# A change to a kernel

A Trainium2 kernel in Tile for eight cores. Each change is traced through the code before it is run; then its result is given, and at the end why.

## The inputs

From the reference program:

~~~python
kernel_name = 'mk_conv_preact_d2_conv_nhwc96_bfefe8'
~~~

The reference program's inputs, by name, type and shape, before any split over the cores:

~~~text
x: bfloat16 [8, 64, 64, 96]
L0_conv_in_proj_w: bfloat16 [384, 96]
L0_conv_conv_w: bfloat16 [192, 1, 3, 3]
L0_conv_conv_b: bfloat16 [192]
L0_conv_x_proj_w: bfloat16 [4, 38, 192]
L0_conv_dt_proj_w: bfloat16 [4, 192, 6]
L0_conv_dt_proj_b: bfloat16 [4, 192]
L0_conv_A_logs: bfloat16 [768, 16]
L0_conv_Ds: bfloat16 [768]
L0_conv_ln_g: bfloat16 [192]
L0_conv_ln_b: bfloat16 [192]
L0_conv_out_proj_w: bfloat16 [96, 192]
L1_conv_W1: bfloat16 [384, 96]
L1_conv_b1: bfloat16 [384]
L1_conv_W2: bfloat16 [96, 384]
L1_conv_b2: bfloat16 [96]
L1_conv_coef: bfloat16 [384, 3]
~~~

## The kernel

This version passes the check below.

~~~python
import numpy as np
import ml_dtypes
import concourse.bass as bass
from concourse import mybir
from concourse.libnrt import PhysicalAddress, get_dma_mask_from_physical, logical_to_physical_core_id
BF = mybir.dt.bfloat16
F32 = mybir.dt.float32
A = mybir.AluOpType
AF = mybir.ActivationFunctionType
PSUM = bass.MemoryType.PSUM
def input_shard_spec():
    return {"x": (("core_a", "core_b", "hbm"), None, None, None)}
def _resample():
    n = 128
    r = np.ones(n)
    r[33:96] = 0.0
    up = np.zeros((n, 64))
    for j in range(64):
        z = np.zeros(n)
        z[2 * j] = 1.0
        up[:, j] = np.fft.ifft(np.fft.fft(z) * 2 * r).real
    r[32] = 0.5
    r[96] = 0.5
    dn = np.zeros((64, n))
    for j in range(n):
        z = np.zeros(n)
        z[j] = 1.0
        dn[:, j] = np.fft.ifft(np.fft.fft(z) * r).real[::2]
    return up, dn
def _consts():
    up, dn = _resample()
    c = np.zeros((128, 840), np.float32)
    c[:, 0:128] = np.eye(128)
    c[0:64, 128:256] = up.T
    c[64:128, 128:256] = up.T
    c[:, 256:320] = dn.T
    m = -np.ones((128, 192), np.float32)
    m[np.arange(128), np.arange(128)] += 192
    c[:, 320:512] = m
    c[:, 512:576] = m[:, 128:192]
    m = -np.ones((128, 192), np.float32)
    m[np.arange(64), 128 + np.arange(64)] += 192
    m[64 + np.arange(64), 128 + np.arange(64)] += 192
    c[:, 576:768] = m
    c[:, 768:832] = m[:, 128:192]
    c[np.arange(128), 832 + np.arange(128) // 64 * 4 + np.arange(128) % 4] = 1.0
    g = np.zeros((96, 96), np.float32)
    for i in range(96):
        for j in range(96):
            if i // 3 == j // 3:
                g[i, j] = 1.0 / 3.0
    return c.astype(ml_dtypes.bfloat16), g
def kernel(tc, ins, outs):
    nc = tc.nc
    V, S, G, T = nc.vector, nc.scalar, nc.gpsimd, nc.tensor
    cnp, gnp = _consts()
    cd = nc.inline_tensor(cnp, name="kconst")
    gd = nc.inline_tensor(gnp, name="kgroup")
    x = ins["x"]
    out = outs[0]
    bc_d = [[nc.dram_tensor("bc_scratch%d%d" % (k, h), (2, 38, 1024), BF) for h in range(2)] for k in range(4)]
    dg_d = [nc.dram_tensor("diag_scratch%d" % i, (16, 128, 1024), BF) for i in range(2)]
    cb_d = nc.dram_tensor("cb_scratch", (4, 2048), BF)
    HL = 2048
    def small(pool, src, shape, name, rearr=None, f32=True, eng=None):
        t = pool.tile(shape, BF, name=name + "_b")
        (eng or nc.sync).dma_start(out=t[:], in_=src)
        if not f32:
            return t
        t2 = pool.tile(shape, F32, name=name)
        G.tensor_copy(t2[:], t[:])
        return t2
    with tc.tile_pool(name="res", bufs=1) as res:
        wcm = tc.tile_pool(name="w", bufs=1)
        wp = wcm.__enter__()
        xv = x.rearrange("b h w c -> (b h w) c")
        pcm = tc.tile_pool(name="pro", bufs=1)
        pp = pcm.__enter__()
        K = res.tile([128, 840], BF, name="K")
        x_sb = pp.tile([128, 32, 96], BF, name="x_sb")
        xpix = xv.rearrange("(p j) c -> p j c", p=128)
        win = pp.tile([128, 3, 96], BF, name="win")
        wr = pp.tile([128, 96], BF, name="wr")
        wi = ins["L0_conv_in_proj_w"]
        cw_m = wp.tile([128, 9], BF, name="cw_m")
        cw_r = wp.tile([128, 9], BF, name="cw_r")
        cwv = ins["L0_conv_conv_w"].rearrange("d a h w -> d (a h w)")
        nc.sync.dma_start(out=x_sb[:, 0:16, :], in_=xpix[:, 0:16, :])
        nc.scalar.dma_start(out=K[:, 0:128], in_=cd[:, 0:128])
        nc.scalar.dma_start(out=x_sb[:, 16:32, :], in_=xpix[:, 16:32, :])
        nc.sync.dma_start(out=win[:], in_=wi.rearrange("(j p) c -> p j c", p=128))
        nc.scalar.dma_start(out=cw_m[:], in_=cwv[0:128])
        nc.sync.dma_start(out=wr[0:64], in_=wi[128:192])
        nc.scalar.dma_start(out=cw_r[0:64], in_=cwv[128:192])
        nc.sync.dma_start(out=wr[64:128], in_=wi[128:192])
        nc.scalar.dma_start(out=cw_r[64:128], in_=cwv[128:192])
        ident = K[:, 0:128]
        UT = K[:, 128:256]
        DT = K[:, 256:320]
        Cm = K[:, 320:576]
        Cr = K[:, 576:832]
        G96 = res.tile([96, 96], F32, name="G96")
        nc.sync.dma_start(out=G96[:], in_=gd[:, :])
        nc.gpsimd.dma_start(out=K[:, 128:840], in_=cd[:, 128:840])
        sel8 = K[:, 832:840]
        ones = res.tile([128, 128], BF, name="ones")
        V.memset(ones[:], 1.0)
        sz_m = res.tile([128, 4096], BF, name="sz_m")
        sz_r = res.tile([128, 4096], BF, name="sz_r")
        Ym = res.tile([128, 4096], BF, name="Ym")
        Uw = res.tile([128, 4096], BF, name="Uw")
        Yr = Uw
        WG = res.tile([128, 4, 96], BF, name="WG")
        G.memset(WG[:], 0.0)
        W1T = res.tile([96, 384], BF, name="W1T")
        W2T = res.tile([128, 3, 96], BF, name="W2T")
        W1n = res.tile([128, 3, 96], BF, name="W1n")
        cb = wp.tile([128, 2], BF, name="cb_b")
        ln = wp.tile([128, 4], BF, name="ln_b")
        dtb_b = wp.tile([128, 6], BF, name="dtb_b")
        Dt_b = wp.tile([128, 6], BF, name="Dt_b")
        Al_b = wp.tile([128, 6, 16], BF, name="Al_b")
        cbv = ins["L0_conv_conv_b"].rearrange("(d o) -> d o", o=1)
        gv = ins["L0_conv_ln_g"].rearrange("(d o) -> d o", o=1)
        bv = ins["L0_conv_ln_b"].rearrange("(d o) -> d o", o=1)
        dbv = ins["L0_conv_dt_proj_b"].rearrange("k d -> d k")
        Dv = ins["L0_conv_Ds"].rearrange("(k d) -> d k", k=4)
        Av = ins["L0_conv_A_logs"].rearrange("(k d) n -> d k n", k=4)
        dwv = ins["L0_conv_dt_proj_w"].rearrange("k d r -> d k r")
        xp = pp.tile([38, 4, 192], BF, name="xp")
        dw = pp.tile([128, 6, 12], BF, name="dw")
        wo = pp.tile([96, 192], BF, name="wo")
        w2 = pp.tile([96, 384], BF, name="w2")
        V.memset(ln[:], 0.0)
        V.memset(dw[:], 0.0)
        sy, sc, gp = nc.sync, nc.scalar, nc.gpsimd
        sc.dma_start(out=cb[:, 0:1], in_=cbv[0:128])
        sy.dma_start(out=cb[0:64, 1:2], in_=cbv[128:192])
        sy.dma_start(out=cb[64:128, 1:2], in_=cbv[128:192])
        sy.dma_start(out=xp[:], in_=ins["L0_conv_x_proj_w"].rearrange("k c d -> c k d"))
        for o in range(2):
            sy.dma_start(out=Al_b[64 * o:64 * o + 64, 4:6, :], in_=Av[128:192, o:4:2, :])
        gp.dma_start(out=Al_b[:, 0:4, :], in_=Av[0:128])
        gp.dma_start(out=dw[:, 0:4, 0:6], in_=dwv[0:128])
        for o in range(2):
            sy.dma_start(out=dw[64 * o:64 * o + 64, 4:6, 6 * o:6 * o + 6], in_=dwv[128:192, o:4:2, :])
        with nc.allow_non_contiguous_dma(reason="tiny vectors"):
            for (dst, v) in ((dtb_b, dbv), (Dt_b, Dv)):
                gp.dma_start(out=dst[:, 0:4], in_=v[0:128])
                for o in range(2):
                    sy.dma_start(out=dst[64 * o:64 * o + 64, 4:6], in_=v[128:192, o:4:2])
        gp.dma_start(out=wo[:], in_=ins["L0_conv_out_proj_w"][:, :])
        gp.dma_start(out=W1n[:], in_=ins["L1_conv_W1"].rearrange("(j p) c -> p j c", p=128))
        gp.dma_start(out=w2[:], in_=ins["L1_conv_W2"][:, :])
        sy.dma_start(out=ln[:, 0:1], in_=gv[0:128])
        sy.dma_start(out=ln[0:64, 1:2], in_=gv[128:192])
        sy.dma_start(out=ln[:, 2:3], in_=bv[0:128])
        sy.dma_start(out=ln[0:64, 3:4], in_=bv[128:192])
        cbf = wp.tile([128, 2], F32, name="cbf")
        V.tensor_copy(cbf[:], cb[:])
        lnf = res.tile([128, 4], F32, name="lnf")
        V.tensor_copy(lnf[:], ln[:])
        dtb = wp.tile([128, 6], F32, name="dtb")
        V.tensor_copy(dtb[:], dtb_b[:])
        Dtf = wp.tile([128, 6], F32, name="Dtf")
        V.tensor_copy(Dtf[:], Dt_b[:])
        An = wp.tile([128, 96], F32, name="An")
        S.activation(An[:], Al_b[:].rearrange("p t n -> p (t n)"), AF.Exp)
        V.tensor_scalar(An[:], An[:], -1.0, None, A.mult)
        cwf_m = wp.tile([128, 9], F32, name="cwf_m")
        V.tensor_copy(cwf_m[:], cw_m[:])
        cwf_r = wp.tile([128, 9], F32, name="cwf_r")
        V.tensor_copy(cwf_r[:], cw_r[:])
        DD = wp.tile([128, 6, 128], BF, name="DD")
        for t in range(6):
            V.tensor_scalar(DD[:, t, :], ident, Dtf[:, t:t + 1], None, A.mult)
        Un = wp.tile([128, 4096], BF, name="Un")
        Yx = Un
        Ux = wp.tile([128, 4096], BF, name="Ux")
        XPT_m = wp.tile([128, 4, 38], BF, name="XPT_m")
        XPT_r = wp.tile([128, 4, 38], BF, name="XPT_r")
        G.memset(XPT_r[:], 0.0)
        G.memset(Ux[64:128], 0.0)
        dtT = wp.tile([12, 6, 128], BF, name="dtT")
        with tc.tile_pool(name="psP", bufs=8, space=PSUM) as psP:
            def pst(shape, dt=F32):
                return psP.tile(shape, dt, tag="p", name="pst")
            xT = pp.tile([96, 4096], BF, name="xT")
            xn = pp.tile([96, 66, 66], BF, name="xn")
            G.memset(xn[:], 0.0)
            st = pp.tile([96, 8, 6], F32, name="st")
            zt = pp.tile([128, 1024], BF, name="zt")
            G.memset(zt[:], 0.0)
            for i in range(2):
                nc.sync.dma_start(out=dg_d[i][:, :, :].rearrange("n p f -> p n f"), in_=zt[:].unsqueeze(1).broadcast_to([128, 16, 1024]))
            for g in range(4):
                pt = pst([96, 8, 128], BF)
                for j in range(8):
                    T.transpose(pt[:, j, :], x_sb[:, g * 8 + j, :], ident)
                S.copy(xT[:].rearrange("c (p j) -> c j p", j=32)[:, g * 8:g * 8 + 8, :], pt[:])
                for m in range(2):
                    V.bn_stats(st[:, 2 * g + m, :], pt[:, 4 * m:4 * m + 4, :].rearrange("c j p -> c (j p)"))
            mv = pp.tile([96, 2], F32, name="mv")
            V.bn_aggr(mv[:], st[:].rearrange("p a b -> p (a b)"))
            eps5 = wp.tile([128, 1], F32, name="eps5")
            V.memset(eps5[:], 1e-5)
            def group_stats(mv, pool, psget, nm):
                e2 = pool.tile([96, 2], F32, name=nm + "e2")
                V.tensor_copy(e2[:, 0:1], mv[:, 0:1])
                V.tensor_tensor(e2[:, 1:2], mv[:, 0:1], mv[:, 0:1], A.mult)
                V.tensor_tensor(e2[:, 1:2], e2[:, 1:2], mv[:, 1:2], A.add)
                pg = psget([96, 2])
                T.matmul(pg[:], lhsT=G96[:], rhs=e2[:], start=True, stop=True)
                gm = pool.tile([96, 4], F32, name=nm + "gm")
                V.tensor_copy(gm[:, 0:2], pg[:])
                V.tensor_tensor(gm[:, 2:3], gm[:, 0:1], gm[:, 0:1], A.mult)
                V.tensor_tensor(gm[:, 1:2], gm[:, 1:2], gm[:, 2:3], A.subtract)
                V.tensor_scalar(gm[:, 1:2], gm[:, 1:2], 1e-5, None, A.add)
                S.activation(gm[:, 3:4], gm[:, 1:2], AF.Sqrt)
                rs = pool.tile([96, 1], F32, name=nm + "rs")
                V.reciprocal(rs[:], gm[:, 3:4])
                return gm, rs
            gm, rs1 = group_stats(mv, pp, lambda s: pst(s), "g1")
            V.tensor_scalar(xn[:, 1:65, 1:65], xT[:].rearrange("p (h w) -> p h w", h=64), gm[:, 0:1], rs1[:, 0:1], A.subtract, A.mult)
            wt_nm = pp.tile([128, 9, 96], BF, name="wt_nm")
            wt_nr = pp.tile([128, 9, 96], BF, name="wt_nr")
            for t in range(9):
                V.tensor_scalar(wt_nm[:, t, :], win[:, 0, :], cwf_m[:, t:t + 1], None, A.mult)
                V.tensor_scalar(wt_nr[:, t, :], wr[:], cwf_r[:, t:t + 1], None, A.mult)
            wT_m = pp.tile([96, 9, 128], BF, name="wT_m")
            wT_r = pp.tile([96, 9, 128], BF, name="wT_r")
            for src, dst in ((wt_nm, wT_m), (wt_nr, wT_r)):
                for lo, hi in ((0, 8), (8, 9)):
                    pt = pst([96, 1024], BF)
                    for t in range(lo, hi):
                        T.transpose(pt[:, (t - lo) * 128:(t - lo + 1) * 128], src[:, t, :], ident)
                    S.copy(dst[:, lo:hi, :].rearrange("p a b -> p (a b)"), pt[:, 0:(hi - lo) * 128])
            wzT = pp.tile([96, 256], BF, name="wzT")
            pt = pst([96, 256], BF)
            T.transpose(pt[:, 0:128], win[:, 1, :], ident)
            T.transpose(pt[:, 128:256], win[:, 2, :], ident)
            V.tensor_copy(wzT[:, 0:192], pt[:, 64:256])
            V.tensor_copy(wzT[:, 192:256], pt[:, 192:256])
            pt = pst([128, 8, 38], BF)
            for i, k in enumerate((0, 2, 1, 3)):
                T.transpose(pt[:, i, :], xp[:, k, 0:128], ident[0:38, 0:38])
                T.transpose(pt[0:64, 4 + i, :], xp[:, k, 128:192], ident[0:38, 0:38])
            V.tensor_copy(XPT_m[:], pt[:, 0:4, :])
            V.tensor_copy(XPT_r[0:64], pt[0:64, 4:8, :])
            pt = pst([12, 6, 128], BF)
            for k in range(6):
                T.transpose(pt[:, k, :], dw[:, k, :], ident)
            V.tensor_copy(dtT[:], pt[:])
            pt = pst([128, 2, 96], BF)
            T.transpose(pt[:, 0, :], wo[:, 0:128], ident[0:96, 0:96])
            T.transpose(pt[0:64, 1, :], wo[:, 128:192], ident[0:96, 0:96])
            for m in range(2):
                V.tensor_scalar(WG[:, 2 * m, :], pt[:, 0, :], lnf[:, 2 * m:2 * m + 1], None, A.mult)
                V.tensor_scalar(WG[0:64, 2 * m + 1, :], pt[0:64, 1, :], lnf[0:64, 2 * m + 1:2 * m + 2], None, A.mult)
            pt = pst([96, 384], BF)
            for j in range(3):
                T.transpose(pt[:, j * 128:(j + 1) * 128], W1n[:, j, :], ident)
            V.tensor_copy(W1T[:], pt[:])
            pt = pst([128, 3, 96], BF)
            for j in range(3):
                T.transpose(pt[:, j, :], w2[:, j * 128:(j + 1) * 128], ident[0:96, 0:96])
            V.tensor_copy(W2T[:], pt[:])
            def nat8(ap, i):
                return ap.rearrange("p (t h w) -> p h w t", t=2, w=32)[:, 8 * i:8 * i + 8]
            def scatter(q, g):
                if q["mixed"]:
                    return
                base = dg_d[q["i"] % 2][g]
                dst = bass.AP(tensor=base.tensor, offset=base.offset, ap=[[1025, 128], [128, 8]])
                src = bc_d[q["k"]][q["c"]][1 - q["f"], 6 + g:7 + g, :].rearrange("o (b r) -> (o r) b", r=128)
                with nc.allow_non_contiguous_dma(reason="diagonals"):
                    nc.sync.dma_start(out=dst, in_=src)
            xd = pp.tile([76, 2, 4096], BF, name="xd")
            for i in range(8):
                sl = slice(i * 512, (i + 1) * 512)
                for m, wt in enumerate((wT_m, wT_r)):
                    pc = pst([128, 512])
                    for t in range(9):
                        dy, dx = t // 3, t % 3
                        T.matmul(pc[:], lhsT=wt[:, t, :], rhs=xn[:, 8 * i + dy:8 * i + dy + 8, dx:dx + 64], start=(t == 0), stop=(t == 8))
                    if m == 0:
                        S.activation(nat8(Un[:], i), pc[:].rearrange("p (h w t) -> p h w t", w=32, t=2), AF.Silu, bias=cbf[:, 0:1])
                    else:
                        S.activation(nat8(Ux[0:64], i), pc[0:64, :].rearrange("p (h w t) -> p h w t", w=32, t=2), AF.Silu, bias=cbf[0:64, 1:2])
                        ov = Ux[64:128, :].rearrange("p (t w h) -> p h t w", t=2, h=32)[:, 4 * i:4 * i + 4]
                        S.activation(ov, pc[64:128, :].rearrange("p (h t w) -> p h t w", t=2, w=64), AF.Silu, bias=cbf[64:128, 1:2])
                for m in range(2):
                    pc = pst([128, 512])
                    T.matmul(pc[:], lhsT=wzT[:, m * 128:m * 128 + 128], rhs=xn[:, 8 * i + 1:8 * i + 9, 1:65], start=True, stop=True)
                    S.activation((sz_m if m == 0 else sz_r)[:, sl], pc[:], AF.Silu)
                for m in range(2):
                    G.tensor_copy(Uw[:].rearrange("p (a w u h) -> p u h a w", a=2, w=32, u=2)[:, m, 4 * i:4 * i + 4],
                                  Un[:].rearrange("p (u h a w) -> p u h a w", u=2, a=2, w=32)[:, m, 4 * i:4 * i + 4])
                for m in range(2):
                    pc = pst([76, 512])
                    for (W_, U_, pn, fl) in ((XPT_m, Un, 128, True), (XPT_r, Ux, 128, False)):
                        rhs = U_[0:pn, :].rearrange("p (t i) -> p t i", t=2)[:, :, 256 * i:256 * i + 256] if m == 0 else nat8(U_[0:pn, :], i)
                        T.matmul(pc[:], lhsT=W_[0:pn, 2 * m:2 * m + 2, :].rearrange("p a b -> p (a b)"), rhs=rhs, start=fl, stop=not fl)
                    if m == 0:
                        V.tensor_copy(xd[:, 0, :].rearrange("p (t i) -> p t i", t=2)[:, :, 256 * i:256 * i + 256], pc[:].rearrange("p (t i) -> p t i", t=2))
                    else:
                        V.tensor_copy(xd[:, 1, :].rearrange("p (t w h) -> p h t w", t=2, h=32)[:, 4 * i:4 * i + 4], pc[:].rearrange("p (h t w) -> p h t w", t=2, w=64))
                def put(eng, k, h):
                    hs = slice(h * 1024, h * 1024 + 1024)
                    eng.dma_start(out=bc_d[k][h][:, :, :].rearrange("t r i -> r t i"), in_=xd[38 * (k // 2):38 * (k // 2) + 38, k % 2, :].rearrange("p (t i) -> p t i", t=2)[:, :, hs])
                if i == 3:
                    put(nc.sync, 0, 0)
                    put(nc.sync, 2, 0)
                    for n in range(16):
                        scatter(dict(i=0, k=0, c=0, f=0, mixed=False), n)
            put(nc.sync, 0, 1)
            put(nc.sync, 2, 1)
            for k in (1, 3):
                for h in range(2):
                    put(nc.sync, k, h)
        pcm.__exit__(None, None, None)
        HW2 = HL // 2
        def ym_w(t, w0, nw):
            return Ym[:].rearrange("p (u h t w) -> p t w u h", u=2, t=2, w=32)[:, t, w0 // 2:(w0 + nw) // 2]
        chunks = []
        for (t, k) in [(0, 0), (2, 2), (1, 1), (3, 3), (4, 0), (5, 2)]:
            back = k >= 2
            for ci, c in enumerate((1, 0) if back else (0, 1)):
                chunks.append(dict(i=len(chunks), t=t, k=k, back=back, c=c, ci=ci, mixed=t >= 4, U=Ux if t >= 4 else (Un if k % 2 == 0 else Uw)))
        zc = wp.tile([128, 2], BF, name="zc")
        V.memset(zc[:], 0.0)
        with tc.tile_pool(name="lp", bufs=2) as lp, tc.tile_pool(name="l3", bufs=3) as l3, \
                tc.tile_pool(name="l1", bufs=1) as l1, tc.tile_pool(name="l2", bufs=2) as l2, tc.tile_pool(name="l4", bufs=4) as l4, \
                tc.tile_pool(name="psA", bufs=2, space=PSUM) as psA, tc.tile_pool(name="psY", bufs=1, space=PSUM) as psY:
            def prep_load(q):
                t, k, c = q["t"], q["k"], q["c"]
                q["cs"] = cs = slice(c * HW2, (c + 1) * HW2)
                nj = 2 if q["mixed"] else 1
                w = 128 // nj
                q["dts"] = d_ = l1.tile([128, 2, HW2], BF, tag="dts", name="dts")
                for j in range(nj):
                    nc.sync.dma_start(out=d_[6 * j:6 * j + 6], in_=bc_d[k + j][c][:, 0:6, :].rearrange("t r i -> r t i"))
                if q["ci"] == 0:
                    q["hst"] = lp.tile([128, 16], BF, tag="hst", name="hst")
            def cb_load(q):
                k, cs = q["k"], q["cs"]
                nj = 2 if q["mixed"] else 1
                w = 128 // nj
                q["cbd"] = cbd = l1.tile([128, HW2], BF, tag="cbd", name="cbd")
                for j in range(nj):
                    nc.sync.dma_start(out=cbd[w * j:w * j + w, :], in_=cb_d[k + j:k + j + 1, cs].broadcast_to([w, HW2]))
            def cb_mul(q):
                V.tensor_tensor(q["cbd"][:], q["cbd"][:], q["du"][:, q["f"], :], A.mult)
            def prep(q, p):
                t, cs = q["t"], q["cs"]
                kk = 12 if q["mixed"] else 6
                if "dl" not in q:
                    q["dl"] = lp.tile([128, 2, HW2], F32, tag="dl", name="dl")
                    q["du"] = lp.tile([128, 2, HW2], BF, tag="du", name="du")
                    q["Uv"] = q["U"][:].rearrange("p (t i) -> p t i", t=2)[:, :, cs]
                pd = psA.tile([128, HW2], F32, tag="S", name="pd")
                for i in range(2):
                    sl = slice(i * 512, (i + 1) * 512)
                    T.matmul(pd[:, sl], lhsT=dtT[0:kk, t, :], rhs=q["dts"][0:kk, p, sl], start=True, stop=True)
                S.activation(q["dl"][:, p, :], pd[:], AF.Softplus, bias=dtb[:, t:t + 1])
                S.copy(q["du"][:, p, :], q["dl"][:, p, :])
            def prep2(q):
                q["d2"] = lp.tile([128, HW2], F32, tag="d2", name="d2")
                V.tensor_tensor(q["du"][:], q["du"][:], q["Uv"], A.mult)
                (G if q["mixed"] else V).tensor_tensor(q["d2"][:], q["dl"][:, 0, :], q["dl"][:, 1, :], A.add)
            def transpose_du(q):
                if q["mixed"]:
                    return
                q["duT"] = lp.tile([128, 8, 128], BF, tag="duT", name="duT")
                pt = psA.tile([128, HW2], F32, tag="S", name="pt")
                for m in range(8):
                    T.matmul(pt[:, m * 128:(m + 1) * 128], lhsT=q["du"][:, 1 - q["f"], m * 128:(m + 1) * 128], rhs=ident, start=True, stop=True)
                S.copy(q["duT"][:], pt[:].rearrange("p (a b) -> p a b", a=8))
            def bcast(dst, q, r, par):
                nj = 2 if q["mixed"] else 1
                w = 128 // nj
                for j in range(nj):
                    nc.sync.dma_start(out=dst[w * j:w * j + w], in_=bc_d[q["k"] + j][q["c"]][par, r:r + 2, :].rearrange("(o r) i -> o r i", o=1).broadcast_to([w, 2, HW2]))
            def two(name, pool=l2):
                return pool.tile([128, 2, HW2], BF, tag=name, name=name)
            def ldB(pr):
                pr["B"] = two("Bb")
                bcast(pr["B"], pr["q"], 6 + pr["n"], pr["q"]["f"])
            def ldD(pr, mixed):
                q, n = pr["q"], pr["n"]
                if q["mixed"] != mixed:
                    return
                pr["D"] = two("D")
                if mixed:
                    bcast(pr["D"], q, 6 + n, 1 - q["f"])
                else:
                    nc.sync.dma_start(out=pr["D"][:], in_=dg_d[q["i"] % 2][n:n + 2].rearrange("n p f -> p n f"))
            def ldCf(pr):
                pr["Cf"] = two("Cf")
                bcast(pr["Cf"], pr["q"], 22 + pr["n"], pr["q"]["f"])
            def ldCs(pr):
                pr["Cs"] = two("Cs")
                bcast(pr["Cs"], pr["q"], 22 + pr["n"], 1 - pr["q"]["f"])
            def asc(st):
                i = st["q"]["t"] * 16 + st["n"]
                return An[:, i:i + 1]
            def expa(st):
                pr = st["pr"]
                if st["m"] == 0:
                    pr["a"] = l2.tile([128, 2, 2, HW2], BF, tag="a", name="a")
                S.activation(pr["a"][:, st["m"]], st["q"]["dl"][:], AF.Exp, scale=asc(st))
            def expa2(st):
                st["a2"] = l3.tile([128, HW2], F32, tag="a2", name="a2")
                S.activation(st["a2"][:], st["q"]["d2"][:], AF.Exp, scale=asc(st))
            def rows2(ap):
                return ap.unsqueeze(1).broadcast_to([128, 2, HW2])
            def mulb(pr):
                q = pr["q"]
                pr["b"] = two("b")
                V.tensor_tensor(pr["b"][:], rows2(q["du"][:, q["f"], :]), pr["B"][:], A.mult)
                if q["mixed"]:
                    pr["bs"] = two("bs")
                    V.tensor_tensor(pr["bs"][:], rows2(q["du"][:, 1 - q["f"], :]), pr["D"][:], A.mult)
            def mule(pr):
                s_ = 1 - pr["q"]["f"]
                (V if pr["i"] == 0 else G).tensor_tensor(pr["b"][:], pr["a"][:, :, s_, :], pr["b"][:], A.mult)
            def pool_w(pr):
                return pr["q"]["mixed"] and pr["n"] in (4, 10)
            def mulw(pr):
                f = pr["q"]["f"]
                pr["w"] = l3.tile([128, 2, HW2], BF, tag="w", name="w")
                ms = slice(0, 1) if pool_w(pr) else slice(0, 2)
                V.tensor_tensor(pr["w"][:, ms], pr["a"][:, ms, f, :], pr["Cf"][:, ms], A.mult)
            def mulw_pool(pr):
                if pool_w(pr):
                    G.tensor_tensor(pr["w"][:, 1], pr["a"][:, 1, pr["q"]["f"], :], pr["Cf"][:, 1], A.mult)
            def pairsum(st):
                pr, q, o = st["pr"], st["q"], st["m"]
                st["S"] = psA.tile([128, HW2], F32, tag="S", name="ps")
                if not q["mixed"]:
                    for m in range(8):
                        sl = slice(m * 128, (m + 1) * 128)
                        T.matmul(st["S"][:, sl], lhsT=q["duT"][:, m, :], rhs=pr["D"][:, o, sl], start=(m % 4 == 0), stop=False)
                for (src, fl) in ((pr.get("bs"), True), (pr["b"], False)):
                    if src is None:
                        continue
                    for i in range(2):
                        sl = slice(i * 512, (i + 1) * 512)
                        T.matmul(st["S"][:, sl], lhsT=ident, rhs=src[:, o, sl], start=fl, stop=not fl)
            def carry_in(pr):
                q, n = pr["q"], pr["n"]
                pr["h"] = l3.tile([128, 2, HW2 + 2], BF, tag="h", name="h")
                c0 = HW2 + 1 if q["back"] else 0
                S.copy(pr["h"][:, :, c0], zc[:, 0:2] if q["ci"] == 0 else q["hst"][:, n:n + 2])
            def carry_out(pr):
                q = pr["q"]
                if q["ci"] == 0:
                    c0 = 1 if q["back"] else HW2
                    S.copy(q["hst"][:, pr["n"]:pr["n"] + 2], pr["h"][:, :, c0])
            def scan(st):
                q = st["q"]
                init = 0.0 if q["ci"] == 0 else q["hst"][:, st["n"]:st["n"] + 1]
                hm, a2, ps = st["pr"]["h"][:, st["m"], 1:HW2 + 1], st["a2"], st["S"]
                if not q["back"]:
                    V.tensor_tensor_scan(hm, a2[:], ps[:], init, A.mult, A.add)
                else:
                    V.tensor_tensor_scan(hm[:, ::-1], a2[:, ::-1], ps[:, ::-1], init, A.mult, A.add)
            def mulz(pr):
                hp = pr["h"][:, :, 2:HW2 + 2] if pr["q"]["back"] else pr["h"][:, :, 0:HW2]
                V.tensor_tensor(pr["w"][:], pr["w"][:], hp, A.mult)
            def mulv(pr):
                pr["v"] = two("v")
                (V if pr["i"] == NP - 1 else G).tensor_tensor(pr["v"][:], pr["h"][:, :, 1:HW2 + 1], pr["Cs"][:], A.mult)
            def ysum(pr, key):
                q, n = pr["q"], pr["n"]
                p = q["f"] if key == "w" else 1 - q["f"]
                if "y" not in q:
                    q["y"] = psY.tile([128, 2, HW2], F32, tag="y", name="y")
                for o in range(2):
                    for i in range(2):
                        sl = slice(i * 512, (i + 1) * 512)
                        T.matmul(q["y"][:, p, sl], lhsT=ident, rhs=pr[key][:, o, sl], start=(n + o == 0), stop=(n + o == 15))
            def extras(q):
                t, c, f, cs, y = q["t"], q["c"], q["f"], q["cs"], q["y"]
                w0 = c * 32
                for p in range(2):
                    for i in range(2):
                        sl = slice(i * 512, (i + 1) * 512)
                        gs = slice(c * HW2 + i * 512, c * HW2 + (i + 1) * 512)
                        acc = [(DD[:, t, :], q["Uv"][:, p, sl])]
                        if p == f:
                            acc.append((ident, q["cbd"][:, sl]))
                        if t == 2:
                            acc.append((ident, Ym[:].rearrange("p (t i) -> p t i", t=2)[:, p, gs]))
                        elif t in (1, 3):
                            acc.append((ident, ym_w(p, w0 + 16 * i, 16)))
                        elif t == 5:
                            acc.append((ident, Yx[:].rearrange("p (t i) -> p t i", t=2)[:, p, gs]))
                        for l_, r_ in acc:
                            T.matmul(y[:, p, sl], lhsT=l_, rhs=r_, start=False, stop=False)
            def finish(q):
                t, c, f, cs, y = q["t"], q["c"], q["f"], q["cs"], q["y"]
                w0 = c * 32
                for p in (f, 1 - f):
                    if t in (0, 2):
                        S.copy(Ym[:].rearrange("p (t i) -> p t i", t=2)[:, p, cs], y[:, p, :])
                    elif t in (1, 3):
                        S.copy(ym_w(p, w0, 32), y[:, p, :].rearrange("p (w u h) -> p w u h", u=2, h=32))
                    elif t == 4:
                        S.copy(Yx[:].rearrange("p (t i) -> p t i", t=2)[:, p, cs], y[:, p, :])
                    else:
                        S.copy(Yr[0:64].rearrange("p (t i) -> p t i", t=2)[:, p, cs], y[0:64, p, :])
                        o = Yr[64:128].rearrange("p (u h t w) -> p t w u h", u=2, t=2, w=32)[:, p, w0 // 2:w0 // 2 + 16]
                        i_ = y[64:128, p, :].rearrange("p (w u h) -> p w u h", u=2, h=32)
                        if q is chunks[-1]:
                            V.tensor_copy(o, i_)
                        else:
                            S.copy(o, i_)
            BC = [two("bs")[:, 0].rearrange("p (k c) -> p k c", k=4) for m in range(2)]
            def cb_ld(k):
                for m in range(2):
                    for h in range(2):
                        nc.sync.dma_start(out=BC[m][64 * h:64 * h + 64, k, :], in_=bc_d[k][h][k // 2, 6 + 16 * m:22 + 16 * m, :].rearrange("n (b c) -> (n b) c", c=256))
            def cb_all():
                V.tensor_tensor(BC[0], BC[0], BC[1], A.mult)
                pc = psA.tile([128, HW2], F32, tag="S", name="pc")
                for i in range(2):
                    T.matmul(pc[0:8, i * 512:(i + 1) * 512], lhsT=sel8, rhs=BC[0][:, 2 * i:2 * i + 2, :].rearrange("p a b -> p (a b)"), start=True, stop=True)
                cbr = BC[1][0:8]
                S.copy(cbr, pc[0:8, :].rearrange("p (a b) -> p a b", a=4))
                nc.sync.dma_start(out=cb_d[:, :].rearrange("k (b c) -> b k c", c=256), in_=cbr)
            pairs = [dict(q=q, n=2 * p) for q in chunks for p in range(8)]
            NP = len(pairs)
            for i, pr in enumerate(pairs):
                pr["i"] = i
                pr["st"] = [dict(pr=pr, q=pr["q"], m=m, n=pr["n"] + m) for m in range(2)]
            def at(fn, i, *a):
                if 0 <= i < NP:
                    fn(pairs[i], *a)
            def at1(fn, i, m):
                if 0 <= i < NP:
                    fn(pairs[i]["st"][m])
            E_ = mybir.EngineType
            with tc.manual_schedule(engines={E_.Activation, E_.DVE, E_.Pool, E_.PE, E_.SP}):
                for q in chunks:
                    q["f"] = 1 if q["back"] else 0
                for q in chunks:
                    if q["ci"] == 1:
                        q["hst"] = None
                q = chunks[0]
                prep_load(q)
                at(ldB, 0)
                at(ldD, 0, False)
                for p in (1 - q["f"], q["f"]):
                    prep(q, p)
                prep2(q)
                for P in range(-2, NP + 2):
                    ci, p = divmod(P, 8)
                    q = chunks[ci] if 0 <= ci < len(chunks) else None
                    nq = chunks[ci + 1] if 0 <= ci < len(chunks) - 1 else None
                    at(ldB, P + 3)
                    at(ldCf, P + 2)
                    at(ldCs, P)
                    at(ldD, P + 2, False)
                    at(ldD, P + 3, True)
                    if P >= 0 and nq is not None:
                        if p == 0:
                            if nq["ci"] == 1:
                                nq["hst"] = q["hst"]
                            prep_load(nq)
                        scatter(nq, 2 * p)
                        scatter(nq, 2 * p + 1)
                    if q is not None and p == 4:
                        cb_load(q)
                    if 1 <= P < 3:
                        cb_ld(2 * P - 2)
                        cb_ld(2 * P - 1)
                    at(ysum, P - 2, "v")
                    if P >= 9 and p == 1:
                        finish(chunks[ci - 1])
                    at(ysum, P - 1, "w")
                    if q is not None and p == 6:
                        extras(q)
                    at(carry_out, P - 1)
                    at1(expa2, P + 1, 0)
                    at1(expa, P + 2, 0)
                    at1(expa, P + 2, 1)
                    if P == -2:
                        transpose_du(chunks[0])
                    if P == 3:
                        cb_all()
                    if nq is not None:
                        if p == 2:
                            prep(nq, 1 - nq["f"])
                        if p == 4:
                            prep(nq, nq["f"])
                        if p == 6:
                            transpose_du(nq)
                    at1(expa2, P + 1, 1)
                    at(carry_in, P + 1)
                    at1(scan, P, 0)
                    at(mulw, P + 1)
                    at1(scan, P, 1)
                    at(mulz, P)
                    at(mulb, P + 2)
                    if nq is not None and p == 5:
                        prep2(nq)
                    if q is not None and p == 5:
                        cb_mul(q)
                    at(mule, P + 1)
                    at(mulw_pool, P + 1)
                    at(mulv, P - 1)
                    at1(pairsum, P + 1, 0)
                    at1(pairsum, P + 1, 1)
        wcm.__exit__(None, None, None)
        with tc.tile_pool(name="t1", bufs=1) as tp, \
                tc.tile_pool(name="psT", bufs=7, space=PSUM) as psT, tc.tile_pool(name="psG", bufs=1, space=PSUM) as psG:
            def ps(shape):
                return psT.tile(shape, F32, tag="t", name="ps")
            x1 = tp.tile([128, 97, 64], BF, name="x1")
            x_w = tp.tile([64, 64, 96], BF, tag="xF", name="x_w")
            nc.sync.dma_start(out=x_w[:], in_=x.rearrange("b h w c -> (b w) h c"))
            coef_b = tp.tile([128, 3, 3], BF, name="coef_b")
            nc.scalar.dma_start(out=coef_b[:], in_=ins["L1_conv_coef"].rearrange("(j p) k -> p j k", p=128))
            b1_b = tp.tile([128, 3], BF, name="b1_b")
            with nc.allow_non_contiguous_dma(reason="tiny vectors"):
                nc.sync.dma_start(out=b1_b[:], in_=ins["L1_conv_b1"].rearrange("(j p) -> p j", p=128))
            b2bc = tp.tile([97, 96], BF, name="b2bc")
            nc.scalar.dma_start(out=b2bc[96:97], in_=ins["L1_conv_b2"].rearrange("(o c) -> o c", o=1))
            E = tp.tile([128, 128, 96], BF, tag="Eg", name="E")
            G.memset(x1[64:128], 0.0)
            G.memset(x1[0:64, 96:97, :], 1.0)
            halfc = tp.tile([128, 1], BF, name="halfc")
            G.memset(halfc[:], 0.5)
            epsl = tp.tile([128, 1], F32, name="epsl")
            G.memset(epsl[:], 1e-5 * 192.0 * 192.0)
            coef = tp.tile([128, 3, 3], F32, name="coef")
            G.tensor_copy(coef[:], coef_b[:])
            b1f = tp.tile([128, 3], F32, name="b1f")
            G.tensor_copy(b1f[:], b1_b[:])
            W2a = tp.tile([128, 3, 96], BF, name="W2a")
            W2b = tp.tile([128, 3, 96], BF, name="W2b")
            for j in range(3):
                G.tensor_scalar(W2a[:, j, :], W2T[:, j, :], coef[:, j, 1:2], 1.0, A.mult, A.mult)
                G.tensor_scalar(W2b[:, j, :], W2T[:, j, :], coef[:, j, 2:3], 1.0, A.mult, A.mult)
            msm = tc.manual_schedule(engines={E_.Activation, E_.DVE, E_.Pool, E_.PE})
            msm.__enter__()
            t3m = tc.tile_pool(name="t3", bufs=3)
            t3 = t3m.__enter__()
            t3xm = tc.tile_pool(name="t3x", bufs=1)
            t3x = t3xm.__enter__()
            def par(ap, i):
                return ap.rearrange("p (t i) -> p t i", t=2)[:, :, i * 256:(i + 1) * 256]
            def nat(ap):
                return ap.rearrange("p (h w t) -> p t h w", t=2, w=32)
            def thw(ap):
                return ap.rearrange("p (t h w) -> p t h w", t=2, w=32)
            G.memset(E[64:128], 0.0)
            pgr = psG.tile([96, 97], F32, name="pgr")
            def centre(i):
                st = {}
                for m in range(2):
                    yc = ps([128, 512])
                    T.matmul(yc[:], lhsT=Cm[:, 128 * m:128 * m + 128], rhs=par(Ym[:], i), start=True, stop=False)
                    T.matmul(yc[:], lhsT=Cr[:, 128 * m:128 * m + 128], rhs=par(Yr[:], i), start=False, stop=True)
                    sq = t3.tile([128, 512], BF, tag="sq%d" % m, name="sq")
                    S.activation(nat(sq[:]), thw(yc[:]), AF.Square)
                    qt = t3.tile([128, 512], BF, tag="q%d" % m, name="qt")
                    V.tensor_tensor(nat(qt[:]), thw(yc[:]), nat((sz_m if m == 0 else sz_r)[:, i * 512:(i + 1) * 512]), A.mult)
                    st[m] = (sq, qt)
                return st
            xrs = []
            def offset(m):
                pr = ps([64, 4, 96])
                for j in range(4):
                    cs = slice((m * 4 + j) * 64, (m * 4 + j + 1) * 64)
                    T.matmul(pr[:, j, :], lhsT=sz_m[:, cs], rhs=WG[:, 2, :], start=True, stop=False)
                    T.matmul(pr[:, j, :], lhsT=sz_r[:, cs], rhs=WG[:, 3, :], start=False, stop=True)
                xr = t3x.tile([64, 4, 96], F32, name="xr%d" % m)
                S.copy(xr[:], pr[:])
                G.tensor_tensor(xr[:], xr[:], x_w[:, m * 4:m * 4 + 4, :], A.add)
                xrs.append(xr)
            def project(i, st):
                for hh in range(2):
                    h0 = i * 8 + hh * 4
                    xr = xrs[2 * i + hh]
                    pp_ = ps([64, 4, 97])
                    for j in range(4):
                        cs = slice((hh * 4 + j) * 64, (hh * 4 + j + 1) * 64)
                        for (o, n0, rm, rr) in ((0, 1, ones[:, 0:1], halfc[:]), (1, 96, WG[:, 0, :], WG[:, 1, :])):
                            dst = pp_[:, j, 96:97] if n0 == 1 else pp_[:, j, 0:96]
                            T.matmul(dst, lhsT=st[0][o][:, cs], rhs=rm, start=True, stop=False)
                            T.matmul(dst, lhsT=st[1][o][:, cs], rhs=rr, start=False, stop=True)
                    sd = t3.tile([64, 4], F32, tag="sd", name="sd")
                    S.activation(sd[:], pp_[:, :, 96], AF.Sqrt, scale=1.0 / 192.0, bias=epsl[0:64, 0:1])
                    rs = t3.tile([64, 4], F32, tag="rs", name="rs")
                    V.reciprocal(rs[:], sd[:])
                    for j in range(4):
                        V.scalar_tensor_tensor(x1[0:64, 0:96, h0 + j], pp_[:, j, 0:96], rs[:, j:j + 1], xr[:, j, :], A.mult, A.add)
            def gram(i):
                for h in range(8 * i, 8 * i + 8):
                    T.matmul(pgr[:], lhsT=x1[:, 0:96, h], rhs=x1[:, 0:97, h], start=(h == 0), stop=(h == 63))
            for m in range(16):
                offset(m)
            sts = {0: centre(0)}
            for i in range(8):
                if i < 7:
                    sts[i + 1] = centre(i + 1)
                if i > 1:
                    gram(i - 2)
                project(i, sts.pop(i))
            gram(6)
            gram(7)
            t3xm.__exit__(None, None, None)
            t3m.__exit__(None, None, None)
            tgm, t2m = tc.tile_pool(name="tg", bufs=1), tc.tile_pool(name="t2", bufs=2)
            tg, t2 = tgm.__enter__(), t2m.__enter__()
            upX = tg.tile([97, 128, 128], BF, name="upX")
            G.memset(upX[96:97], 1.0)
            ev = [0]
            def evac(o, i, engs=(0, 1)):
                e = engs[ev[0] % len(engs)]
                ev[0] += 1
                if e == 0:
                    S.copy(o, i)
                elif e == 1:
                    V.tensor_copy(o, i)
                else:
                    G.tensor_copy(o, i)
            for c4 in range(24):
                pu = ps([64, 4, 128])
                for j in range(4):
                    T.matmul(pu[:, j, :], lhsT=x1[:, c4 * 4 + j, :], rhs=UT, start=True, stop=True)
                evac(E[0:64, :, c4 * 4:c4 * 4 + 4].rearrange("p w c -> p c w"), pu[:], (0, 1))
                if c4 == 4:
                    e2 = tp.tile([96, 2], F32, name="e2")
                    dg = tp.tile([96, 96], F32, name="dg")
                    V.tensor_tensor(dg[:], pgr[:, 0:96], ident[0:96, 0:96], A.mult)
                    V.tensor_reduce(e2[:, 1:2], dg[:], mybir.AxisListType.X, A.add)
                    V.tensor_copy(e2[:, 0:1], pgr[:, 96:97])
                    pg2 = ps([96, 2])
                    T.matmul(pg2[:], lhsT=G96[:], rhs=e2[:], start=True, stop=True)
                    gm2 = tp.tile([96, 4], F32, name="gm2")
                    V.tensor_scalar(gm2[:, 0:2], pg2[:], 1.0 / 4096.0, None, A.mult)
                    V.tensor_tensor(gm2[:, 2:3], gm2[:, 0:1], gm2[:, 0:1], A.mult)
                    V.tensor_tensor(gm2[:, 1:2], gm2[:, 1:2], gm2[:, 2:3], A.subtract)
                    V.tensor_scalar(gm2[:, 1:2], gm2[:, 1:2], 0.0, 1e-5, A.max, A.add)
                    S.activation(gm2[:, 3:4], gm2[:, 1:2], AF.Sqrt)
                    r2 = tp.tile([96, 1], F32, name="r2")
                    V.reciprocal(r2[:], gm2[:, 3:4])
                    W1p = tp.tile([96, 384], BF, name="W1p")
                    V.tensor_scalar(W1p[:], W1T[:], r2[:, 0:1], None, A.mult)
                    mb = tp.tile([96, 1], BF, name="mb")
                    V.tensor_copy(mb[:], gm2[:, 0:1])
                if c4 == 12:
                    b1p = tp.tile([128, 3], F32, name="b1p")
                    v0 = tp.tile([128, 3], F32, name="v0")
                    pb = ps([128, 3])
                    for j in range(3):
                        T.matmul(pb[:, j:j + 1], lhsT=W1p[:, j * 128:(j + 1) * 128], rhs=mb[:], start=True, stop=True)
                    V.tensor_tensor(b1p[:], b1f[:], pb[:], A.subtract)
                    V.tensor_tensor(v0[:], b1p[:], coef[:, :, 1], A.mult)
                    V.tensor_tensor(v0[:], v0[:], coef[:, :, 0], A.add)
                    pq = ps([96, 96])
                    for j in range(3):
                        T.matmul(pq[:], lhsT=W1n[:, j, :], rhs=W2a[:, j, :], start=(j == 0), stop=(j == 2))
                    GT = tp.tile([97, 96], BF, name="GT")
                    V.tensor_scalar(GT[0:96], pq[:], r2[:, 0:1], None, A.mult)
                    vb = tp.tile([128, 3, 97], BF, name="vb")
                    for j in range(3):
                        V.tensor_scalar(vb[:, j, :], ones[:, 0:97], v0[:, j:j + 1], None, A.mult)
            for w4 in range(32):
                pu = ps([96, 4, 128])
                for j in range(4):
                    T.matmul(pu[:, j, :], lhsT=E[:, w4 * 4 + j, :], rhs=UT, start=True, stop=True)
                evac(upX[0:96, w4 * 4:w4 * 4 + 4, :], pu[:], (0, 1))
            pk = ps([97, 96])
            for j in range(3):
                T.matmul(pk[:], lhsT=vb[:, j, :], rhs=W2T[:, j, :], start=(j == 0), stop=(j == 2))
            V.tensor_tensor(GT[96:97, :], pk[96:97, :], b2bc[96:97, :], A.add)
            g = tp.tile([128, 96, 128], BF, tag="Eg", name="g")
            def hidden(w4):
                sq = t2.tile([128, 3, 512], BF, tag="sq", name="sq")
                ux = upX[0:96, w4 * 4:w4 * 4 + 4, :].rearrange("p w h -> p (w h)")
                for j in range(3):
                    ph = ps([128, 512])
                    T.matmul(ph[:], lhsT=W1p[:, j * 128:(j + 1) * 128], rhs=ux, start=True, stop=True)
                    if j == 1:
                        hb = t2.tile([128, 512], BF, tag="hb", name="hb")
                        V.tensor_scalar(hb[:], ph[:], b1p[:, j:j + 1], None, A.add)
                        G.tensor_tensor(sq[:, j, :], hb[:], hb[:], A.mult)
                    else:
                        S.activation(sq[:, j, :], ph[:], AF.Square, bias=b1p[:, j:j + 1])
                return sq
            def mix(w4, sq):
                pg = ps([128, 4, 96])
                for wj in range(4):
                    for j in range(3):
                        T.matmul(pg[:, wj, :], lhsT=sq[:, j, wj * 128:(wj + 1) * 128], rhs=W2b[:, j, :], start=(j == 0), stop=False)
                    T.matmul(pg[:, wj, :], lhsT=upX[:, w4 * 4 + wj, :], rhs=GT[:], start=False, stop=True)
                evac(g[:, :, w4 * 4:w4 * 4 + 4].rearrange("p c w -> p w c"), pg[:], (1, 1, 0))
            prev = hidden(0)
            for w4 in range(32):
                nxt = hidden(w4 + 1) if w4 < 31 else None
                mix(w4, prev)
                prev = nxt
            F = tp.tile([128, 96, 64], BF, tag="xF", name="F")
            oT = tp.tile([64, 64, 96], BF, tag="oT", name="oT")
            for c8 in range(12):
                pf = ps([128, 8, 64])
                for j in range(8):
                    T.matmul(pf[:, j, :], lhsT=g[:, c8 * 8 + j, :], rhs=DT, start=True, stop=True)
                evac(F[:, c8 * 8:c8 * 8 + 8, :], pf[:], (0, 1))
            for c8 in range(12):
                pf = ps([64, 8, 64])
                for j in range(8):
                    c = c8 * 8 + j
                    T.matmul(pf[:, j, :], lhsT=x1[:, c, :], rhs=ident[:, 0:64], start=True, stop=False)
                    T.matmul(pf[:, j, :], lhsT=F[:, c, :], rhs=DT, start=False, stop=True)
                evac(oT[:, :, c8 * 8:c8 * 8 + 8].rearrange("p w c -> p c w"), pf[:], (0, 1))
            msm.__exit__(None, None, None)
            t2m.__exit__(None, None, None)
            tgm.__exit__(None, None, None)
            tem = tc.tile_pool(name="te", bufs=1)
            te = tem.__enter__()
            every = te.tile([64, 8, 6144], BF, name="every")
            mine = oT[:].rearrange("p w c -> p (w c)")
            with tc.collective(replica_groups=[list(range(8))], shared_outs=[every[:]], sems=4) as cc:
                for arm in tc.SwitchCoreId([E_.Pool]):
                    me = arm.logical % 8
                    at_ = [PhysicalAddress.from_phys(logical_to_physical_core_id(arm.logical - me + r, arm.node_id_4), node_id=arm.node_id_4) for r in range(8)]
                    masks = [get_dma_mask_from_physical(p.phys, at_[0].phys) for p in at_]
                    for j in range(4):
                        ws = slice(j * 1536, j * 1536 + 1536)
                        if me:
                            cc.remote_dma(every[:, me, ws], mine[:, ws], remote_sem=cc.sems[j], pid=at_[0].pnc, routing_id=at_[0].rid, dma_engine_mask=masks[me])
                            continue
                        if j == 0:
                            cc.wait_entry_barrier(synchronizes=[every[:]])
                            nc.gpsimd.dma_start(out=out[0].rearrange("h w c -> h (w c)"), in_=mine)
                        cc.wait_inc(cc.sems[j], sum(bin(m).count("1") for m in masks[1:]), acquire=[every[:, :, ws]])
                        nc.gpsimd.dma_start(out=out[1:8, :, 16 * j:16 * j + 16, :].rearrange("b h w c -> h b (w c)"), in_=every[:, 1:8, ws])
            tem.__exit__(None, None, None)
~~~

## The check

Each version is built for the chip and then run in the instruction-level simulator with its race detector on. The run must end, and the outputs must be finite and agree with the reference within bounds. A version can fail by a data race, a semaphore race, a deadlock, NaN or inf, wrong values, a read of memory that it has not written, or a refusal by the build. The simulator fills memory that was never written with NaN and refuses most reads of bytes that still belong to an earlier tile. Tile gives a tile its slot at its first write; tiles of one tag take their slots in the order in which the code first writes them, while other ready work may be reordered; a deadlock over slots is found when the kernel is built.

## Change 1, to the kernel above

~~~diff
--- before.py
+++ after.py
@@ -363,7 +363,8 @@
                     sl = slice(i * 512, (i + 1) * 512)
                     T.matmul(pd[:, sl], lhsT=dtT[0:kk, t, :], rhs=q["dts"][0:kk, p, sl], start=True, stop=True)
                 S.activation(q["dl"][:, p, :], pd[:], AF.Softplus, bias=dtb[:, t:t + 1])
-                S.copy(q["du"][:, p, :], q["dl"][:, p, :])
+            def dl_copy(q):
+                S.copy(q["du"][:], q["dl"][:])
             def prep2(q):
                 q["d2"] = lp.tile([128, HW2], F32, tag="d2", name="d2")
                 V.tensor_tensor(q["du"][:], q["du"][:], q["Uv"], A.mult)
@@ -407,7 +408,7 @@
             def expa(st):
                 pr = st["pr"]
                 if st["m"] == 0:
-                    pr["a"] = l2.tile([128, 2, 2, HW2], BF, tag="a", name="a")
+                    pr["a"] = l3.tile([128, 2, 2, HW2], BF, tag="a", name="a")
                 S.activation(pr["a"][:, st["m"]], st["q"]["dl"][:], AF.Exp, scale=asc(st))
             def expa2(st):
                 st["a2"] = l3.tile([128, HW2], F32, tag="a2", name="a2")
@@ -428,7 +429,7 @@
                 return pr["q"]["mixed"] and pr["n"] in (4, 10)
             def mulw(pr):
                 f = pr["q"]["f"]
-                pr["w"] = l3.tile([128, 2, HW2], BF, tag="w", name="w")
+                pr["w"] = l3.tile([128, 2, HW2], BF, tag="w", name="w")[:]
                 ms = slice(0, 1) if pool_w(pr) else slice(0, 2)
                 V.tensor_tensor(pr["w"][:, ms], pr["a"][:, ms, f, :], pr["Cf"][:, ms], A.mult)
             def mulw_pool(pr):
@@ -467,10 +468,10 @@
                     V.tensor_tensor_scan(hm[:, ::-1], a2[:, ::-1], ps[:, ::-1], init, A.mult, A.add)
             def mulz(pr):
                 hp = pr["h"][:, :, 2:HW2 + 2] if pr["q"]["back"] else pr["h"][:, :, 0:HW2]
-                V.tensor_tensor(pr["w"][:], pr["w"][:], hp, A.mult)
+                V.tensor_tensor(pr["w"], pr["w"], hp, A.mult)
             def mulv(pr):
-                pr["v"] = two("v")
-                (V if pr["i"] == NP - 1 else G).tensor_tensor(pr["v"][:], pr["h"][:, :, 1:HW2 + 1], pr["Cs"][:], A.mult)
+                pr["v"] = v = pr["h"][:, :, 1:HW2 + 1]
+                (V if pr["i"] == NP - 1 else G).tensor_tensor(v, v, pr["Cs"][:], A.mult)
             def ysum(pr, key):
                 q, n = pr["q"], pr["n"]
                 p = q["f"] if key == "w" else 1 - q["f"]
@@ -553,8 +554,9 @@
                 at(ldD, 0, False)
                 for p in (1 - q["f"], q["f"]):
                     prep(q, p)
+                dl_copy(q)
                 prep2(q)
-                for P in range(-2, NP + 2):
+                for P in range(-3, NP + 2):
                     ci, p = divmod(P, 8)
                     q = chunks[ci] if 0 <= ci < len(chunks) else None
                     nq = chunks[ci + 1] if 0 <= ci < len(chunks) - 1 else None
@@ -572,9 +574,9 @@
                         scatter(nq, 2 * p + 1)
                     if q is not None and p == 4:
                         cb_load(q)
-                    if 1 <= P < 3:
-                        cb_ld(2 * P - 2)
-                        cb_ld(2 * P - 1)
+                    if 0 <= P < 2:
+                        cb_ld(2 * P)
+                        cb_ld(2 * P + 1)
                     at(ysum, P - 2, "v")
                     if P >= 9 and p == 1:
                         finish(chunks[ci - 1])
@@ -583,21 +585,21 @@
                         extras(q)
                     at(carry_out, P - 1)
                     at1(expa2, P + 1, 0)
-                    at1(expa, P + 2, 0)
-                    at1(expa, P + 2, 1)
+                    at1(expa, P + 3, 0)
+                    at1(expa, P + 3, 1)
                     if P == -2:
                         transpose_du(chunks[0])
-                    if P == 3:
+                    at(carry_in, P + 1)
+                    at1(expa2, P + 1, 1)
+                    if P == 2:
                         cb_all()
                     if nq is not None:
-                        if p == 2:
+                        if p == 3:
                             prep(nq, 1 - nq["f"])
                         if p == 4:
-                            prep(nq, nq["f"])
+                            dl_copy(nq)
                         if p == 6:
                             transpose_du(nq)
-                    at1(expa2, P + 1, 1)
-                    at(carry_in, P + 1)
                     at1(scan, P, 0)
                     at(mulw, P + 1)
                     at1(scan, P, 1)
@@ -611,6 +613,8 @@
                     at(mulw_pool, P + 1)
                     at(mulv, P - 1)
                     at1(pairsum, P + 1, 0)
+                    if nq is not None and p == 3:
+                        prep(nq, nq["f"])
                     at1(pairsum, P + 1, 1)
         wcm.__exit__(None, None, None)
         with tc.tile_pool(name="t1", bufs=1) as tp, \
~~~

### Trace

1. Hunks in order.
   - `prep` loses its per-parity `S.copy` into `du`. A new `dl_copy(q)` copies both parities, `[128, 2, 1024]` F32 to BF.
   - Tag "a" moves from `l2` (2 slots) to `l3` (3 slots).
   - `pr["w"]` becomes an access pattern, and `mulz` drops its `[:]`.
   - `mulv` no longer allocates tag "v"; it multiplies in place in columns 1..1024 of `h`.
   - A `dl_copy` is added before the loop, and the loop starts at P = -3.
   - `cb_ld` runs at P = 0, 1, and `cb_all` at P = 2.
   - `expa` runs for P+3.
   - `carry_in` moves ahead of `expa2(P+1, 1)`, and both now precede `cb_all` and `prep`.
   - `prep(nq, 1-f)` is at p = 3, `dl_copy(nq)` at p = 4, and `prep(nq, f)` at p = 3 between the two `pairsum` calls.

2. Space. One "a" tile is 2·2·1024·2 = 8192 bytes per partition, so a third slot adds 8192. Tag "v" was two slots of 2·1024·2 = 4096 bytes, so 8192 go away. The net growth is 0, and no PSUM tag grows.

3. First trip. P = -3 gives `divmod` (-1, 5), so `q` and `nq` are both None. `at(ldB, P + 3)` loads B(0) a second time, and pair 0's key now names the second tile. The first B tile has one writer and no reader, so its release depends only on that DMA. B(1) at P = -2 then takes its slot after that. `ldD(0, True)` returns because chunk 0 is not mixed. `expa` for pair 0 reads `dl`, which both pre-loop `prep` calls wrote. Every other index is negative and is skipped by `at`. The second load is wasted work only.

4. Does the "a" rotation hold? a(n) is written at iteration n-3 and read by `mule(n)`, `mulw(n)` and `mulw_pool(n)` at iteration n-1. a(n+3) is written at iteration n, after all of those in code order. For n = 0: written at -3, read at -1, replaced at 0. Three slots suffice, with no wait on a later instruction.

5. Does in-place `mulv` destroy something still needed? For pair n, `scan` and `mulz(n)` are at iteration n. At iteration n+1 `at(carry_out, P - 1)` comes before `at(mulv, P - 1)`, so column 1024 (or 1 when backward) is saved before it is overwritten. `mulz` reads `h` one iteration earlier. No scan of a later pair reads this `h`; the second chunk half starts from `hst`. These hazards are on one tile, so the generated waits order Activation, DVE and Pool. For pair 95 the product runs on V and the same order holds.

6. Does `h` now need a fourth slot? Its last reader is now `ysum(n, "v")` at iteration n+2. h(n+3) is first written by `carry_in(P + 1)` at the same iteration, and `at(ysum, P - 2, "v")` stands earlier there. That gives h(0) written at -1 and last read at 2, with h(3) written at 2. Activation waits on PE matmuls that are already earlier in code; those wait on `mulv(P-2)` from the previous iteration. Three slots close.

7. Operand legality of `v`. The matmul moving operand starts at element 1 of a BF row, 2 bytes in. The Trainium skill's SBUF page requires a start at a multiple of the element size, which holds. Partitions come from dim 0 and the 512 columns end at 1024 of 1026. Pool reads and writes SBUF only, with output equal to input element for element. `pr[key][:, o, sl]` and `pr["w"][:, ms]` slice an access pattern, as the printed code also does on `BC[m]`.

8. Is `du` complete before each reader? Before the loop: two `prep`, `dl_copy`, then `prep2`. For `nq`: both halves of `dl` are written at p = 3, `dl_copy` at p = 4, `V.tensor_tensor(q["du"][:], ...)` at p = 5, `transpose_du` at p = 6, and the first `mulb` at p = 6. All keep order. The earliest `expa` on the new chunk is p = 5 (P+3), after both softplus writes at p = 3. `d2` is written at p = 5 and first read at p = 7.

9. Slot reuse of `dl`, `du` and `dts`. `dl` of chunk ci+1 replaces that of ci-1, whose last `expa` and `prep2` lie in earlier iterations. The same holds for `du`, whose last `mulb` for ci-1 is at its p = 5. The single `dts` slot is rewritten at p = 0, after the previous chunk's p = 3 matmuls.

10. Can the two PSUM slots of tag "S" deadlock at p = 3? Take P = 3; S(3,0) and S(3,1) are live.
    - First `pd` waits for `scan(3,0)`. That scan needs a2(3,0) and S(3,0), so it does not wait on this `pd`.
    - S(4,0) takes the slot of S(3,1) after `scan(3,1)`.
    - Second `pd` takes the first one's slot after its Softplus. On Activation that Softplus follows `expa2(4,1)`, which may wait for a2(3,0) to be freed by `scan(3,0)`; no cycle.
    - S(4,1) takes the second `pd`'s slot after its Softplus. Were it instead to take S(4,0)'s slot, it would wait for `scan(4,0)`, whose inputs a2(4,0), h(4) and S(4,0) are all ready without S(4,1).

    Between them, `pairsum(4,0)` needs `mule(4)`, whose a(4) was written at P = 1 and whose b comes from P = 2. The wait graph has no cycle.

11. `cb_all` at P = 2. `cb_ld` fills k = 0, 1 at P = 0 and k = 2, 3 at P = 1, so all of BC is written first. `pc` waits for `scan(2,0)`, which does not need it. `pairsum(3,1)` takes `pc`'s slot after `S.copy(cbr, ...)`. `cb_d` is written at P = 2 and read by `cb_load` at P = 4. Moving it off P = 3 also avoids meeting the two `prep` tiles. The `bs` slots are not wanted again until the mixed chunks.

12. Moved `carry_in`. For the first pair of a second half it reads `hst` at p = 7, columns 0 and 1. Those were stored by `carry_out` at p = 1 of the same chunk, and `nq["hst"] = q["hst"]` was set at p = 0. It closes.

13. Last trips. At P = 97, `ysum(95, "v")` precedes `finish(chunks[11])`, as `divmod(97, 8)` = (12, 1). Accumulation flags and rounding of w and v are unchanged, v still being a BF product.

14. No fault remains. The riskiest new access is `mulv` overwriting `h`, closed by `at(carry_out, P - 1)` standing before it and by `at(ysum, P - 2, "v")` standing before the next `carry_in`. Next is the four-tile PSUM sequence at p = 3, closed by the Softplus release in step 10. The forecast is a pass.

Verdict before the run: it passes the check (chance of passing: 88 in 100).

### Result

The version passed the check.

## Why change 1 passed

A near version produced NaN or inf:

~~~text
concourse.bass_interp.WorkerFailure: Worker process crashed during simulation: 1 (exit code 1), 2 (exit code 1), 3 (exit code 1), 4 (exit code 1), 5 (exit code 1), 6 (exit code 1), 7 (exit code 1), 8 (exit code 1)
Worker 1 raised bass_rust.NonfiniteError: cb_scratch has 131072 nan elements, 100%
(The other workers' errors are in this exception's `raised`, and on stderr.)
~~~

From that version to this one:

~~~diff
--- before.py
+++ after.py
@@ -575,7 +575,7 @@
                     if q is not None and p == 4:
                         cb_load(q)
-                    if 1 <= P < 3:
-                        cb_ld(2 * P - 2)
-                        cb_ld(2 * P - 1)
+                    if 0 <= P < 2:
+                        cb_ld(2 * P)
+                        cb_ld(2 * P + 1)
                     at(ysum, P - 2, "v")
                     if P >= 9 and p == 1:
@@ -592,5 +592,5 @@
                     at(carry_in, P + 1)
                     at1(expa2, P + 1, 1)
-                    if P == 4:
+                    if P == 2:
                         cb_all()
                     if nq is not None:
~~~

The code's order decides. `cb_load(q)` at `p == 4` reads `cb_d`, and nothing fills that buffer except the last DMA of `cb_all`. For chunk 0 the read falls at P = 4, and it stands above `cb_all` in the loop body.

This version has `if P == 2:` on `cb_all`, so the write comes two iterations before the read. The inputs keep pace: `if 0 <= P < 2:` loads k = 0, 1 at P = 0 and k = 2, 3 at P = 1, and BC is complete before `cb_all` multiplies it.

The near version has `if P == 4:`, the same iteration as the read but below it, so the first `cb_load` reads a buffer that the program has not yet written. The message fits: `cb_scratch has 131072 nan elements, 100%`. The buffer holds 4·2048 = 8192 elements, while the broadcast read is 128·1024 = 131072, so the count is that of the unmixed `cb_load`. The message names the buffer, and the order names the reader: chunk 0's load is the only `cb_load` above the write, since chunk 1's falls at P = 12. The kernel before the change was protected by `if P == 3:`.

The other risks close in code order too: `carry_out` and `mulz` precede the in-place `mulv`, and the "v" `ysum` precedes the `carry_in` that reuses the slot.

The trace in hindsight. Step 11 holds the line that matters: "`cb_d` is written at P = 2 and read by `cb_load` at P = 4", which is exactly the order that the near version breaks. The closing step ranked the `mulv` overwrite and the PSUM sequence above it, though no run shown faults either. Recounted: the "a" growth of 8192 bytes equals the removed "v" slots, and the h, a and S rotations hold. The pass settles the slot question of step 10 for this version, since a deadlock over slots is found at the build; chip behaviour is not run.

To carry over. When a change shifts the iteration of a block that fills a DRAM scratch buffer, compare its new place with the first load from that buffer, including the order of the two inside one loop body when both fall in the same iteration.
